# A change to a kernel

A Trainium2 kernel in raw Bass. Each change is traced through the code before it is run; then its result is given, and at the end why.

## The inputs

The reference program's inputs, by name, type and shape:

~~~text
x: float32 [3125, 64]
src: int32 [103125]
dst: int32 [103125]
edge_attr_32: float32 [103125, 32]
edge_attr_64: float32 [103125, 64]
edge_type_200: int32 [103125]
edge_weight: float32 [103125]
node_vec: float32 [3125]
L0_gnn_rel_emb: float32 [2, 200, 64]
L0_gnn_w_loop: float32 [2, 64, 64]
L0_gnn_w_fwd: float32 [2, 64, 64]
L0_gnn_w_bwd: float32 [2, 64, 64]
L1_gnn_msg_w1: float32 [2, 96, 64]
L1_gnn_msg_b1: float32 [2, 64]
L1_gnn_msg_w2: float32 [2, 64, 64]
L1_gnn_msg_b2: float32 [2, 64]
L1_gnn_upd_w1: float32 [128, 64]
L1_gnn_upd_b1: float32 [64]
L1_gnn_upd_w2: float32 [64, 64]
L1_gnn_upd_b2: float32 [64]
L2_gnn_init_w: float32 [64, 128]
L2_gnn_init_b: float32 [128]
L2_gnn_te_w1: float32 [128, 128]
L2_gnn_te_b1: float32 [128]
L2_gnn_te_w2: float32 [128, 128]
L2_gnn_te_b2: float32 [128]
L2_gnn_gat_w0: float32 [128, 256]
L2_gnn_att_src0: float32 [8, 32]
L2_gnn_att_dst0: float32 [8, 32]
L2_gnn_gat_b0: float32 [256]
L2_gnn_adj_w0: float32 [128, 256]
L2_gnn_adj_b0: float32 [256]
L2_gnn_bn_g0: float32 [256]
L2_gnn_bn_b0: float32 [256]
L2_gnn_gat_w1: float32 [256, 256]
L2_gnn_att_src1: float32 [8, 32]
L2_gnn_att_dst1: float32 [8, 32]
L2_gnn_gat_b1: float32 [256]
L2_gnn_adj_w1: float32 [256, 256]
L2_gnn_adj_b1: float32 [256]
L2_gnn_bn_g1: float32 [256]
L2_gnn_bn_b1: float32 [256]
L2_gnn_gat_w2: float32 [256, 128]
L2_gnn_att_src2: float32 [8, 16]
L2_gnn_att_dst2: float32 [8, 16]
L2_gnn_gat_b2: float32 [128]
L2_gnn_adj_w2: float32 [256, 128]
L2_gnn_adj_b2: float32 [128]
L2_gnn_bn_g2: float32 [128]
L2_gnn_bn_b2: float32 [128]
L2_gnn_out_w: float32 [128, 64]
L2_gnn_out_b: float32 [64]
L3_gnn_WQ: float32 [64, 64]
L3_gnn_bQ: float32 [64]
L3_gnn_WK: float32 [64, 64]
L3_gnn_bK: float32 [64]
L3_gnn_WE: float32 [64, 64]
L3_gnn_bE: float32 [64]
L3_gnn_WV: float32 [64, 64]
L3_gnn_bV: float32 [64]
~~~

## The kernel

This version passes the check below. Parts that the changes do not touch are left out, as marked.

~~~python
from contextlib import ExitStack
import numpy as np
import concourse.bass as bass
from concourse import mybir
F32 = mybir.dt.float32
I32 = mybir.dt.int32
BF16 = mybir.dt.bfloat16
ALU = mybir.AluOpType
ACT = mybir.ActivationFunctionType
AX = mybir.AxisListType
P = 128
N, E, DIM = 3125, 103125, 64
NB = -(-N // P)
NP = NB * P
GROUP = 4
GE = GROUP * P
PAIR = 2
BATCH = PAIR * GROUP
TURN_STEPS = 8
TURNS = -(-((E + NB * (P - 1)) // P) // (TURN_STEPS * BATCH))
STEPS = TURNS * TURN_STEPS
TILES = STEPS * BATCH
KT = -(-TILES // P)
# ... lines 24 to 27 left out
LEVELS = [(size, TURNS * sum(sizes.count(size) for sizes in SIZES)) for size in (8, 4, 2, 1)]
# ... lines 29 to 38 left out
HALF_REL = 100
HEADS = 8
PARTS = 3
RING, TWO = 4, 2
FAR = -1.0e30
CHUNK = 512
SPAN = 4
SPANS = [(b, min(SPAN, NB - b)) for b in range(0, NB, SPAN)]
ds = bass.ds
class Mem:
    pass
def build(nc, a, out):
    m = Mem()
    m.norms = 0
    with ExitStack() as ctx:
        def sb(name, shape, dt=F32):
            return ctx.enter_context(nc.sbuf_tensor(name, shape, dt))
        def dram(name, shape, dt=F32):
            return nc.dram_tensor(name, shape, dt, kind="Internal").ap()
        m.dst_rows = dram("dst_rows", [NTP, P])
        m.rel_rows = dram("rel_rows", [NTP, P])
# ... lines 60 to 65 stand in the diff
        m.node_count = dram("node_count", [NP, 1])
        m.node_start = dram("node_start", [NP, 1])
        m.x_table = dram("x_table", [NP, DIM])
        m.pre_table = dram("pre_table", [NP, 2 * DIM])
        m.xw_table = dram("xw_table", [NP, 272])
        m.xw_table2 = dram("xw_table2", [NP, 144])
        m.ident = sb("ident", [P, P])
        m.iota_row = sb("iota_row", [P, P])
        m.iota_col = sb("iota_col", [P, 1])
        m.ones = sb("ones", [P, P])
        m.src_i = sb("src_i", [P, NTP], I32)
        m.dst_l = sb("dst_l", [P, NTP])
        m.w_fwd = sb("w_fwd", [P, NTP])
        m.w_bwd = sb("w_bwd", [P, NTP])
        m.run_end = sb("run_end", [P, NTP])
        m.unsorted = sb("unsorted", [1, 1], I32)
        m.late = sb("late", [P, KT])
        m.blk_col = sb("blk_col", [P, KT])
        m.first_col = sb("first_col", [P, KT], I32)
        m.first_tab = sb("first_tab", [1, TURNS * TURN_BLOCKS], I32)
# ... lines 86 to 88 left out
        m.ps = [ctx.enter_context(nc.psum_tensor(f"bank{i}", [P, 512], F32)) for i in range(8)]
# ... lines 90 to 105 left out
        with ExitStack() as c:
            def cb(name, shape, dt=F32):
                return c.enter_context(nc.sbuf_tensor(name, shape, dt))
# ... lines 109 to 114 left out
            for layer in range(3):
                gat_tables(nc, m, a, layer, cur)
                gat_pass(nc, m, layer)
                gat_nodes(nc, m, a, layer, cur, nxt)
# ... lines 119 to 131 left out
class Stage:
    def __init__(self, nc, name):
        self.nc, self.name, self.stack, self.sems = nc, name, ExitStack(), []
    def sem(self, name):
        s = self.nc.alloc_semaphore(f"{self.name}_{name}")
        self.sems.append(s)
        return s
    def pair(self, name):
        return [self.sem(f"{name}_{q}") for q in range(2)]
    def sb(self, name, shape, dt=F32):
        return self.stack.enter_context(self.nc.sbuf_tensor(f"{self.name}_{name}", shape, dt))
    def pair_sb(self, name, shape, dt=F32):
        return [self.sb(f"{name}_{q}", shape, dt) for q in range(2)]
# ... lines 145 to 151 left out
def spread(ap, count):
    return ap.unsqueeze(2).to_broadcast([ap.shape[0], ap.shape[1], count])
def repeat(ap, count):
    return ap.unsqueeze(1).to_broadcast([ap.shape[0], count, ap.shape[1]])
def constants(nc, m):
    with Stage(nc, "const") as st:
        made = st.sem("const_made")
        zeroed = st.sem("ident_zeroed")
        with nc.Block() as block:
            @block.gpsimd
            def _(pool):
                pool.iota(m.iota_row[:, :], [[1, P]], base=0, channel_multiplier=0,
                          allow_small_or_imprecise_dtypes=True).then_inc(made, 1)
                pool.iota(m.iota_col[:, :], [[1, 1]], base=0, channel_multiplier=1,
# ... lines 166 to 173 left out
def group_tables(nc, m, a):
    with Stage(nc, "groups") as st:
        loaded, cast, counted, totals = st.sem("dst_loaded"), st.sem("dst_cast"), st.sem("counted"), st.sem("totals")
        step, idx_made, placed, turned = st.sem("step"), st.sem("ids_made"), st.sem("groups_placed"), st.sem("blocks_turned")
# ... lines 178 to 180 left out
        first = st.sb("first_edge", [P, NB + 1])
# ... lines 182 to 185 left out
        SEG = len(LEVELS) * NB
        count, begin = st.sb("count", [P, SEG]), st.sb("begin", [P, SEG])
# ... lines 188 to 193 left out
        ids, limit, offset = (slots[:, i, :] for i in range(3))
# ... lines 195 to 197 left out
        def tables():
            for tab, rows in ((m.block_tab, blk_ps), (m.first_tab, first_ps)):
                groups = tab[0:1, :].rearrange("o (t s) -> o t s", s=HALF_BLOCKS)
                for i, t in enumerate(range(0, 2 * TURNS, CUT)):
                    size = min(CUT, 2 * TURNS - t)
                    tiles = rows[i][0:1, 0:size * HALF].rearrange("o (t c) -> o t c", t=size)
                    at = 0
                    for r in range(HALF_TURN):
                        tile = r * BATCH
                        for z in SIZES[r]:
                            yield groups[:, t:t + size, at:at + 1], tiles[:, :, tile:tile + 1]
                            at, tile = at + 1, tile + z
        with nc.Block() as block:
# ... lines 211 to 215 left out
            def _(dve):
                n = [0]
                def then(ins):
                    n[0] += 1
                    ins.then_inc(step, 1)
                    dve.wait_ge(step, n[0])
# ... lines 222 to 282 left out
            def _(pe):
# ... lines 284 to 286 left out
                for t, rows in ((m.blk_col, blk_ps), (clip, first_ps)):
                    for k in range(KT):
                        at = k % GROUP * P
                        ins = pe.transpose(rows[k // GROUP][0:1, at:at + P], t[:, k:k + 1], m.ident[:, :])
                ins.then_inc(turned, 1)
def edge_columns(nc, m, a):
    with Stage(nc, "cols") as st:
        gathered = st.sem("edges_gathered")
        ready, turned, kept, wrote = st.sem("rows_ready"), st.sem("turned"), st.sem("kept"), st.sem("rows_written")
        step = st.sem("step")
# ... lines 297 to 299 left out
        src, dst, rel = (st.sb(n, [P, KT, P]) for n in ("src", "dst", "rel"))
        wf, wb, end, run = (st.sb(n, [P, KT, P]) for n in ("wf", "wb", "end", "run"))
        tmp = st.sb("tmp", [P, KT, P])
        count, counted = st.sb("count", [P, P]), st.sem("counted")
        COLUMNS = [(k, min(SPAN, KT - k)) for k in range(0, KT, SPAN)]
        with nc.Block() as block:
            @block.sync
            def _(sp):
                sp.wait_ge(ready, 1)
                for rows, tile in ((m.dst_rows, dst), (m.rel_rows, rel), (m.run_rows, run)):
                    sp.dma_start(rows.rearrange("(k p) e -> p k e", p=P), tile[:, :, :]).then_inc(wrote, 16)
# ... lines 311 to 325 left out
            def _(dve):
                n = [0]
                def then(ins):
                    n[0] += 1
                    ins.then_inc(step, 1)
                    dve.wait_ge(step, n[0])
# ... lines 332 to 394 left out
def sort_edges(nc, m, a):
    with Stage(nc, "sort") as st:
        loaded, cast, zeroed, cleared = st.sem("loaded"), st.sem("cast"), st.sem("zeroed"), st.sem("cleared")
        picked, spread_out, row_made, matched, earlier = (st.sem(s) for s in ("picked", "diagonal", "row", "matched", "earlier"))
# ... lines 399 to 409 left out
        diag, same, before = st.sb("diag", [ER, ER]), st.sb("same", [ER, ER]), st.sb("before", [ER, ER])
        base, total, within, new = (st.sb(s, [ER, 1]) for s in ("base", "total", "within", "new"))
# ... lines 412 to 417 left out
        with nc.Block() as block:
            @block.sync
            def _(sp):
                with sp.If(is_unsorted(sp, m) > 0):
# ... lines 422 to 428 left out
                    with sp.Fori(0, EC) as c:
                        sp.wait_ge(delivered, c + 1)
                        sp.dma_start(at32[:, :].unsqueeze(1), attr32[:, ds(c, 1), :]).then_inc(attr_in, 16)
                        sp.dma_start(at64[:, :].unsqueeze(1), attr64[:, ds(c, 1), :]).then_inc(attr_in, 16)
            @block.gpsimd
            def _(pool):
                def at(index):
                    return bass.IndirectOffsetOnAxis(ap=index, axis=0)
                with pool.If(is_unsorted(pool, m) > 0):
# ... lines 438 to 443 left out
                    with pool.Fori(0, EC) as c:
                        pool.wait_ge(picked, c * 2 + 2)
                        pool.sem_inc(passed, 1)
                        pool.indirect_dma_start(base[:, :], None, m.node_count, at(index[:, :])).then_inc(got, 16)
                        pool.wait_ge(renewed, c + 1)
                        pool.sem_inc(passed, 1)
                        pool.indirect_dma_start(m.node_count, at(index[:, :]), new[:, :], None).then_inc(counted, 16)
# ... lines 451 to 454 left out
                    with pool.Fori(0, EC) as c:
                        pool.wait_ge(chosen, c * 2 + 2)
                        pool.sem_inc(passed, 1)
                        pool.indirect_dma_start(base[:, :], None, m.node_start, at(index[:, :])).then_inc(found, 16)
# ... lines 459 to 461 left out
                        pool.indirect_dma_start(m.sorted_edges, at(pos_i[:, 0:1]), value[:, :], None).then_inc(rows_sent, 16)
                        pool.indirect_dma_start(m.sorted_attr_32, at(pos_i[:, 0:1]), at32[:, :], None).then_inc(attr_sent, 16)
                        pool.indirect_dma_start(m.sorted_attr_64, at(pos_i[:, 0:1]), at64[:, :], None).then_inc(attr_sent, 16)
# ... lines 465 to 468 left out
            def _(dve):
                with dve.If(is_unsorted(dve, m) > 0):
# ... lines 471 to 500 left out
                    with dve.Fori(0, EC) as c:
                        dve.wait_ge(delivered, c + 1)
                        dve.tensor_copy(index[:, :], edges[:, ds(c, 1), 1]).then_inc(chosen, 1)
                        dve.tensor_copy(value[:, :].unsqueeze(1), edges[:, ds(c, 1), :]).then_inc(chosen, 1)
# ... lines 505 to 518 left out
class Step:
# ... lines 520 to 525 left out
    def at(self, per, plus):
# ... lines 527 to 531 left out
    def of(self, ring):
        return self.r % ring
    def total(self, per, plus):
        return self.at(per * TURN_STEPS, per * self.r + plus)
    def count(self, per, plus):
        return self.at(per * (TURN_STEPS // RING), per * (self.r // RING) + plus)
    def before(self, weights, plus=0, lag=0):
        ahead, r = divmod(self.r - lag, TURN_STEPS)
        return self.at(sum(weights), sum(weights) * ahead + sum(weights[:r]) + plus)
    def loaded(self, weights):
        return self.at(sum(weights[self.q::RING]), sum(weights[self.q:self.r + 1:RING]))
# ... lines 543 to 546 left out
    def step(self):
        return ds(self.total(1, 0), 1)
def pipeline(eng, *parts):
    last = max(part[0] for part in parts)
    early = max([part[0] + part[2] for part in parts if len(part) > 2], default=0)
    head = -(-max(last, early) // TURN_STEPS) * TURN_STEPS
    def at(times):
        for t in times:
            for lag, part, *count in parts:
                if 0 <= t - lag < (count[0] if count else STEPS):
                    part(Step(None, t - lag))
    at(range(head))
    with eng.Fori(head // TURN_STEPS, TURNS) as turn:
        for r in range(TURN_STEPS):
            for lag, part, *count in parts:
                if not count:
                    part(Step(turn, r - lag))
    at(range(STEPS, STEPS + last))
def in_turn(first, second):
    for i in range(len(SPANS) + 1):
        if i < len(SPANS):
            first(i, *SPANS[i])
        if i:
            second(i - 1, *SPANS[i - 1])
def blocks_by_two(eng, part):
    with eng.Fori(0, NB // 2) as t:
        for q in range(2):
            part(t * 2 + q if q else t * 2, q)
    if NB % 2:
        part(NB - 1, 0)
def ring_sb(st, name, size, shape, dt=F32):
    return [st.sb(f"{name}_{q}", shape, dt) for q in range(size)]
def ring_sem(st, name, size):
    return [st.sem(f"{name}_{q}") for q in range(size)]
def wait_past(eng, sem, value):
    if not isinstance(value, int) or value > 0:
        eng.wait_ge(sem, value)
def blocks_of(nc, eng, m, n, with_last=False):
    more = BLOCKS_OF[n.r - 1] if with_last else 0
    groups = ds(n.before(BLOCKS_OF, -more), more + n.blocks)
    _, ids = nc.values_load_multi_w_load_instructions(m.block_tab[0:1, groups], engines=[eng.engine], min_val=0, max_val=NB - 1,
                                                        skip_runtime_bounds_check_because="group_tables makes them in range")
    return ids
class Gather:
    def __init__(self, nc, m, st, table, width):
        self.m, self.table = m, table
        self.rows = ring_sb(st, "rows", RING, [P, BATCH, width])
        self.index = ring_sb(st, "index", RING, [P, BATCH], I32)
        self.index_made = st.sem("index_made")
        self.gathered = ring_sem(st, "gathered", RING)
        self.passed = st.sem("passed")
    def bring_index(self, act):
        def part(n):
            wait_past(act, self.gathered[n.q], n.count(16 * BATCH, 0))
            act.activation(self.index[n.q][:, :], self.m.src_i[:, n.items()], ACT.Copy).then_inc(self.index_made, 1)
        return part
    def program(self, pool, used):
        def gather(n):
# ... lines 605 to 607 left out
            for j in range(BATCH):
                pool.indirect_dma_start(self.rows[n.q][:, j, :], None, self.table,
                                        bass.IndirectOffsetOnAxis(ap=self.index[n.q][:, j:j + 1], axis=0))\
                    .then_inc(self.gathered[n.q], 16)
        pipeline(pool, (0, gather))
    def wait(self, eng, n):
        eng.wait_ge(self.gathered[n.q], n.count(16 * BATCH, 16 * BATCH))
class Hot:
    def __init__(self, m, st, ring):
        self.m, self.ring = m, ring
        self.half = ring_sb(st, "hot_half", RING, [P, BATCH, P], BF16)
        self.full = ring_sb(st, "hot", ring, [P, BATCH, P])
        self.hot_in = ring_sem(st, "hot_in", RING)
# ... lines 621 to 623 left out
    def load(self, sp):
        def part(n):
            q = n.q
            sp.wait_ge(self.widened, n.total(1, 1))
            sp.dma_start(self.half[q][:, :, :].rearrange("p b e -> p (b e)").unsqueeze(1), self.m.edge_hots[:, n.step(), :])\
              .then_inc(self.hot_in[q], 16)
        return part
    def widen(self, act, summed, sums):
        def part(n):
            q = n.q
            act.wait_ge(self.hot_in[q], n.count(16, 16))
            wait_past(act, summed, n.before(sums, 0, self.ring - 1))
            act.activation(self.full[n.of(self.ring)][:, :, :], self.half[q][:, :, :], ACT.Copy).then_inc(self.widened, 1)
        return part
    def wait(self, eng, n):
        eng.wait_ge(self.widened, n.total(1, RING + 1))
def sum_groups(pe, n, hot, msg, banks, width, summed):
    for g, tiles in enumerate(n.groups):
        for j in tiles:
            ins = pe.matmul(place(banks, g, width), hot[:, j, :], msg[:, j, 0:width], start=j == tiles[0], stop=j == tiles[-1])
    ins.then_inc(summed, 1)
def add_groups(nc, dve, m, n, banks, width, added):
    for g, b in enumerate(blocks_of(nc, dve, m, n)):
        dve.wait_ge(added, n.before(BLOCKS_OF, g + 1))
        dst = m.acc[:, ds(b, 1), 0:width]
        dve.tensor_tensor(dst, dst, place(banks, g, width).unsqueeze(1), ALU.add).then_inc(added, 1)
def wait_added(eng, n, added):
    wait_past(eng, added, n.before(BLOCKS_OF, 1, 1))
def place(banks, g, width):
    each = CHUNK // width
    return banks[g // each][:, g % each * width:(g % each + 1) * width]
def compgcn_pass(nc, m, a, layer, table):
# ... lines 656 to 672 stand in the diff
            minus_row = st.sb("minus_row", [P, 1])
# ... lines 674 to 679 stand in the diff
            @block.gpsimd
            def _(pool):
                g.program(pool, comp_made)
            @block.sync
            def _(sp):
                def load_ids(n):
# ... lines 686 to 692 stand in the diff
                    sp.dma_start(dst[q][:, :], m.dst_rows[n.tiles(), :].rearrange("g e -> (g e)").partition_broadcast(P))\
                      .then_inc(dst_in[q], 16)
                def store_hots(n):
                    q = n.q
                    sp.wait_ge(hot_made, n.total(1, 1))
                    sp.dma_start(m.edge_hots[:, n.step(), :], half[n.q][:, :, :].rearrange("p b e -> p (b e)").unsqueeze(1))\
# ... lines 699 to 712 stand in the diff
                    q = n.q
                    act.wait_ge(dst_in[q], n.count(16, 16))
                    wait_past(act, dhot_out[q], n.count(16, 0))
                    act.activation(dhot[q][:, :], dst[q][:, :], ACT.Abs, bias=minus_row[:, 0:1]).then_inc(dst_far, 1)
                    act.wait_ge(dst_far, n.total(1, RING + 1))
                    act.activation(dhot[q][:, :], dhot[q][:, :], ACT.Relu, scale=-1.0, bias=m.ones[:, 0:1]).then_inc(dst_hot, 1)
                def widen(n):
# ... lines 720 to 730 stand in the diff
            @block.vector
# ... lines 732 to 739 stand in the diff
                    wait_past(dve, hot_out[n.q], n.count(16, 0))
# ... lines 741 to 779 stand in the diff
                    q = n.of(TWO)
                    if first:
                        pe.wait_ge(hot_wide, n.total(1, RING + 1))
                    else:
                        hot.wait(pe, n)
# ... lines 785 to 793 stand in the diff
        product, stored, written = st.sem("product"), st.sem("stored"), st.sem("written")
        w_agg, w_loop = st.sb("w_agg", [P, DIM]), st.sb("w_loop", [DIM, DIM])
        tall, tall_x = st.pair_sb("tall", [P, SPAN * P]), st.pair_sb("tall_x", [DIM, SPAN * P])
        agg_t, x_t, res = m.ps[0:2], m.ps[2:4], m.ps[4:6]
        with nc.Block() as block:
            @block.sync
            def _(sp):
                sp.dma_start(w_agg[0:DIM, :], a["L0_gnn_w_fwd"][layer]).then_inc(loaded, 16)
                sp.dma_start(w_agg[DIM:P, :], a["L0_gnn_w_bwd"][layer]).then_inc(loaded, 16)
                sp.dma_start(w_loop[:, :], a["L0_gnn_w_loop"][layer]).then_inc(loaded, 16)
                if layer == 0:
                    for i, (b, size) in enumerate(SPANS):
                        sp.wait_ge(stored, i + 1)
                        sp.dma_start(m.x_table[b * P:(b + size) * P, :].rearrange("(i p) d -> p i d", p=P), y[:, b:b + size, :])\
                          .then_inc(written, 16)
                    sp.wait_ge(written, 16 * len(SPANS))
            @block.vector
            def _(dve):
                for i, (b, size) in enumerate(SPANS):
                    dve.wait_ge(turned, i + 1)
                    if i >= 2:
# ... lines 815 to 840 left out
            def _(act):
                def keep(i, b, size):
# ... lines 843 to 845 left out
                    act.activation(tall[i % 2][:, 0:size * P], agg_t[i % 2][:, 0:size * P], ACT.Copy).then_inc(agg_kept, 1)
# ... lines 847 to 851 left out
def residual_norm(nc, m, y):
    with Stage(nc, f"norm{m.norms}") as st:
        m.norms += 1
        step, rooted = st.sem("step"), st.sem("rooted")
# ... lines 856 to 858 left out
        with nc.Block() as block:
            @block.vector
            def _(dve):
                n = [0]
                def then(ins):
                    n[0] += 1
                    ins.then_inc(step, 1)
                    dve.wait_ge(step, n[0])
# ... lines 867 to 877 left out
            def _(act):
                act.wait_ge(step, 7)
                act.activation(var[:, :], var[:, :], ACT.Sqrt).then_inc(rooted, 1)
def project_nodes(nc, m, name, parts, tile, table, table_width):
    width = DIM * len(parts)
    each = CHUNK // width
    with Stage(nc, name) as st:
# ... lines 885 to 887 left out
        tall = st.pair_sb("tall", [DIM, SPAN * P])
        turn_ps, res = m.ps[0:2], [m.ps[2:4], m.ps[4:6]]
        with nc.Block() as block:
            @block.sync
            def _(sp):
                for i, (weight, shift) in enumerate(parts):
                    part = slice(i * DIM, (i + 1) * DIM)
                    sp.dma_start(w[:, part], weight).then_inc(loaded, 16)
                    sp.dma_start(bias[:, part], shift.partition_broadcast(P)).then_inc(loaded, 16)
# ... lines 897 to 913 left out
            def _(pe):
# ... lines 915 to 920 left out
                def products(i, b, size):
# ... lines 922 to 924 left out
                    for k in range(size):
                        at = k % each * width
# ... lines 927 to 932 left out
            def _(act):
                for i, (b, size) in enumerate(SPANS):
# ... lines 935 to 937 left out
                    act.activation(tall[i % 2][:, 0:size * P], turn_ps[i % 2][0:DIM, 0:size * P], ACT.Copy).then_inc(kept, 1)
# ... lines 939 to 942 left out
def load_attr(nc, sp, m, attr, sorted_attr, tile, turned, loaded, *more):
    def load(source):
        def part(n):
            q = n.q
            _, firsts = nc.values_load_multi_w_load_instructions(m.first_tab[0:1, ds(n.before(BLOCKS_OF), n.blocks)],
                                                                 engines=[sp.engine], min_val=0, max_val=E - SIZES[n.r][-1] * P,
                                                                 skip_runtime_bounds_check_because="group_tables makes them in range")
            sp.wait_ge(turned, n.total(1, 1))
            for tiles, e in zip(n.groups, firsts):
                e = nc.s_assert_within(e, 0, E - len(tiles) * P, skip_runtime_bounds_check_because="group_tables limits them by group")
                sp.dma_start(tile[q][:, tiles.start:tiles.stop, :],
                             source[ds(e, len(tiles) * P), :].rearrange("(j p) d -> p j d", p=P)).then_inc(loaded[q], 16)
        return part
# ... lines 956 to 959 left out
def message_pass(nc, m, a):
    HID, ED = 2 * DIM, 32
    with Stage(nc, "msg") as st:
        g = Gather(nc, m, st, m.pre_table, HID)
        hot = Hot(m, st, TWO)
        w_zeroed, w_loaded, attr_loaded = st.sem("w_zeroed"), st.sem("w_loaded"), ring_sem(st, "attr_loaded", RING)
        turned, evacuated, edge_part = st.sem("turned"), st.sem("evacuated"), st.sem("edge_part")
        pre_made, msg_made = st.sem("pre"), st.sem("msg")
# ... lines 968 to 972 left out
        msg = st.pair_sb("msg_s", [P, BATCH, HID + 1])
        turn_ps, time_ps, edge_ps, sum_ps = m.ps[0], m.ps[1], [m.ps[2:4], m.ps[4:6]], m.ps[6:8]
# ... lines 975 to 979 left out
        EACH = CHUNK // (HID + 1)
# ... lines 981 to 987 left out
        with nc.Block() as block:
# ... lines 989 to 992 left out
            def _(sp):
# ... lines 994 to 1000 left out
                sp.dma_start(ang[:, 0:N], a["node_vec"].partition_broadcast(P)).then_inc(node_in, 16)
# ... lines 1002 to 1004 left out
                for tile, name in ((b_in, "init_b"), (b1, "te_b1"), (b2, "te_b2")):
                    sp.dma_start(tile[:, :], a["L2_gnn_" + name].unsqueeze(1)).then_inc(node_in, 16)
# ... lines 1007 to 1009 left out
            def _(act):
                def keep(n):
# ... lines 1012 to 1014 left out
                    act.activation(attr_t[q][:, :], turn_ps[:, 0:PAIR * P], ACT.Copy).then_inc(evacuated, 1)
                def rectify(n):
# ... lines 1017 to 1019 left out
                    act.activation(msg[q][:, :, 0:HID], pre[q][:, :, :], ACT.Relu).then_inc(msg_made, 1)
                def wave(n):
                    part = chunk_of(n)
                    act.wait_ge(angled, n.total(7, 7))
                    act.activation(rnd[:, part], ang[:, part], ACT.Sin).then_inc(sined, 1)
# ... lines 1025 to 1036 left out
            def _(dve):
                def preactivations(n):
                    q = n.of(TWO)
                    dve.wait_ge(edge_part, n.total(1, TWO + 1))
                    dve.wait_ge(msg_made, n.total(1, 1))
                    g.wait(dve, n)
                    for i in range(PAIR):
                        part = slice(i * GROUP, (i + 1) * GROUP)
# ... lines 1045 to 1047 left out
                def adds(n):
                    ids = blocks_of(nc, dve, m, n)
# ... lines 1050 to 1056 left out
                def angles(n):
                    part, done = chunk_of(n), n.total(7, 0)
# ... lines 1059 to 1074 left out
                for q in range(TWO):
                    dve.memset(msg[q][:, :, HID:HID + 1], 1.0).then_inc(msg_made, 1)
# ... lines 1077 to 1081 left out
            def _(pe):
# ... lines 1083 to 1097 left out
                def sums(n):
                    q = n.of(TWO)
                    hot.wait(pe, n)
                    pe.wait_ge(msg_made, n.total(1, TWO + 1))
                    for k, groups in enumerate(SHARES[n.r]):
                        s = sum(SUMS[:n.r]) + k - TWO
                        wait_past(pe, added, n.at(TURN_BLOCKS, upto[s] + 1 - (TURN_BLOCKS if s < 0 else 0)))
# ... lines 1105 to 1123 left out
def message_nodes(nc, m, a):
    with Stage(nc, "msg_nodes") as st:
# ... lines 1126 to 1132 left out
        y, both = st.sb("y", [P, NB, DIM]), st.sb("both", [P, NB, P])
# ... lines 1134 to 1144 left out
        with nc.Block() as block:
            @block.sync
            def _(sp):
                sp.dma_start(w2[:, :], a["L1_gnn_msg_w2"].rearrange("l i o -> (l i) o")).then_inc(loaded, 16)
                sp.dma_start(b2[:, :], a["L1_gnn_msg_b2"][0].partition_broadcast(P)).then_inc(loaded, 16)
                sp.dma_start(b2b[:, :], a["L1_gnn_msg_b2"][1].partition_broadcast(P)).then_inc(loaded, 16)
                sp.dma_start(w_u1[:, :], a["L1_gnn_upd_w1"]).then_inc(loaded, 16)
                sp.dma_start(w_u2[:, :], a["L1_gnn_upd_w2"]).then_inc(loaded, 16)
                sp.dma_start(b_u1[:, :], a["L1_gnn_upd_b1"].unsqueeze(1)).then_inc(loaded, 16)
                sp.dma_start(b_u2[:, :], a["L1_gnn_upd_b2"].partition_broadcast(P)).then_inc(loaded, 16)
# ... lines 1155 to 1219 left out
            def _(act):
                def keep(i, b, size):
# ... lines 1222 to 1224 left out
                    act.activation(tall[i % 2][:, 0:size * P], t_ps[i % 2][:, 0:size * P], ACT.Copy).then_inc(kept, 1)
                def keep_joined(i, b, size):
# ... lines 1227 to 1229 left out
                    act.activation(both_t[i % 2][:, 0:size * P], bt_ps[:, 0:size * P], ACT.Copy).then_inc(joined_kept, 1)
# ... lines 1231 to 1238 left out
def diffusion_embed(nc, m, a, cur):
    with Stage(nc, "embed") as st:
# ... lines 1241 to 1243 left out
        with nc.Block() as block:
# ... lines 1245 to 1248 left out
            def _(dve):
                for i, (b, size) in enumerate(SPANS):
                    dve.wait_ge(product, i + 1)
                    part = cur[:, 0, b * P:(b + size) * P]
                    dve.tensor_tensor(part, part, o_ps[i % 2][:, 0:size * P], ALU.add).then_inc(stored, 1)
            @block.scalar
            def _(act):
                for i, (b, size) in enumerate(SPANS):
# ... lines 1257 to 1259 left out
                    act.activation(tall[i % 2][:, 0:size * P], t_ps[i % 2][0:DIM, 0:size * P], ACT.Copy).then_inc(kept, 1)
# ... lines 1261 to 1283 left out
def activate(act, m, layer, cur, counted):
    ot = gat_shape(layer - 1)[1] // P
    def part(i, b, size):
# ... lines 1287 to 1291 left out
def gat_tables(nc, m, a, layer, cur):
    kt, c, wide, full, both = gat_columns(layer)
    width = HEADS * c
    with Stage(nc, f"gat_tab{layer}") as st:
        loaded, folded, padded, active = st.sem("loaded"), st.sem("folded"), st.sem("padded"), st.sem("active")
        product, kept, terms, written, step = (st.sem(s) for s in ("product", "kept", "terms", "written", "step"))
# ... lines 1298 to 1304 left out
        with nc.Block() as block:
            @block.sync
            def _(sp):
                for k in range(kt):
                    sp.dma_start(w[:, k, 0:width], a[f"L2_gnn_gat_w{layer}"][k * P:(k + 1) * P, :]).then_inc(loaded, 16)
# ... lines 1310 to 1319 left out
            def _(dve):
                n = [0]
                def then(ins):
                    n[0] += 1
                    ins.then_inc(step, 1)
                    dve.wait_ge(step, n[0])
                dve.memset(m.acc[:, :, 0:wide].rearrange("p b (h e) -> p b h e", h=HEADS)[:, :, :, c:c + 1], 1.0).then_inc(padded, 1)
                dve.wait_ge(loaded, 16 * (kt + 2))
                for k in range(kt):
                    for i in range(2):
                        at = width + HEADS * i
# ... lines 1331 to 1333 left out
                for b in range(NB):
                    dve.wait_ge(kept, b + 1)
                    dve.tensor_copy(m.acc[:, b, wide:both], m.ps[b % DEEP][:, width:width + 2 * HEADS]).then_inc(terms, 1)
# ... lines 1337 to 1340 left out
                for k in range(PARTS):
                    part = m.dst_parts[:, :, k, :]
# ... lines 1343 to 1371 left out
def gat_pass(nc, m, layer):
    _, c, wide, full, both = gat_columns(layer)
    ROWS, MOST = BATCH * HEADS, max(BLOCKS_OF)
    with Stage(nc, f"gat{layer}") as st:
        table = m.xw_table if c == 32 else m.xw_table2
        gather, hots = Gather(nc, m, st, table, full), Hot(m, st, RING)
        rows, hot = gather.rows, hots.full
        took, packed, turn_passed = st.sem("took"), st.sem("packed"), st.sem("turn_passed")
        runs_in, dhot_in = ring_sem(st, "runs_in", RING), ring_sem(st, "dhot_in", RING)
# ... lines 1381 to 1386 left out
        msg_made, summed = st.sem("msg_made"), st.sem("summed")
        msg = ring_sb(st, "msg_s", TWO, [P, BATCH, wide])
# ... lines 1389 to 1399 left out
        turn_ps, back_ps, pick_ps, row_ps, sum_ps, e_ps, own_ps = m.ps[0], m.ps[1], m.ps[2], m.ps[3], m.ps[4:6], m.ps[6], m.ps[7]
# ... lines 1401 to 1405 left out
        with nc.Block() as block:
# ... lines 1407 to 1410 left out
            def _(sp):
                def load_runs(n):
                    sp.wait_ge(scanned, n.total(1, 1))
                    sp.dma_start(runs[n.q][:, :], m.run_rows[n.tiles(), :]
                                 .unsqueeze(1).to_broadcast([BATCH, HEADS, P])).then_inc(runs_in[n.q], 16)
                def load_dhot(n):
                    q = n.q
                    sp.wait_ge(dst_rows, n.total(1, 1))
                    sp.dma_start(dhot[q][:, :].unsqueeze(1), m.dst_hots[:, n.step(), :]).then_inc(dhot_in[q], 16)
# ... lines 1420 to 1424 left out
            def _(act):
                def bring(n):
                    q = n.of(TWO)
                    ids = blocks_of(nc, act, m, n)
# ... lines 1429 to 1436 left out
                    act.activation(ends[q][:, :, HEADS:HEADS + 1], m.run_end[:, n.items()].unsqueeze(2), ACT.Copy).then_inc(flagged, 1)
                def pack(n):
                    gather.wait(act, n)
# ... lines 1440 to 1455 left out
            def _(dve):
# ... lines 1457 to 1478 left out
                def maxima(n):
                    q = n.of(TWO)
                    view = pick_ps[:, 0:BATCH * (HEADS + 1)].rearrange("p (b h) -> p b h", b=BATCH)
                    first = n.turn is None and n.total(1, 0) == 0
                    ids = blocks_of(nc, dve, m, n, not first)
# ... lines 1484 to 1530 left out
                def messages(n):
# ... lines 1532 to 1553 left out
                def adds_early(n):
                    ids = earlier or blocks_of(nc, dve, m, n)
# ... lines 1556 to 1558 left out
                def adds_late(n):
                    ids = earlier or blocks_of(nc, dve, m, n)
# ... lines 1561 to 1578 left out
            def _(pe):
# ... lines 1580 to 1614 left out
                def sums(half):
                    def part(n):
# ... lines 1617 to 1632 left out
def gat_nodes(nc, m, a, layer, cur, nxt):
# ... lines 1634 to 1637 left out
    with Stage(nc, f"gat_nodes{layer}") as st:
        loaded, step, inverted, staged = st.sem("loaded"), st.sem("step"), st.sem("inverted"), st.sem("staged")
# ... lines 1640 to 1752 left out
def attention_tables(nc, m, a):
    parts = [(a[f"L3_gnn_W{k}"], a[f"L3_gnn_b{k}"]) for k in "KVQ"]
    with Stage(nc, "att_tab") as st:
        kvq, rest, step = st.sb("kvq", [P, NB, 3 * DIM]), st.sb("rest", [P, NB, DIM]), st.sem("step")
# ... lines 1757 to 1767 left out
def attention_pass(nc, m, a):
# ... lines 1769 to 1771 left out
    with Stage(nc, "att") as st:
        g = Gather(nc, m, st, m.pre_table, 2 * DIM)
        hot = Hot(m, st, TWO)
# ... lines 1775 to 1778 left out
        msg_made, summed, added = st.sem("msg"), st.sem("summed"), st.sem("added")
# ... lines 1780 to 1786 left out
        msg = st.pair_sb("msg_s", [P, BATCH, DIM])
        turn_ps, e_ps, edge_ps, row_ps, sum_ps = m.ps[0], m.ps[1], m.ps[2:4], m.ps[4:6], m.ps[6:8]
        by_item = lambda bank: bank[:, :].rearrange("p (b d) -> p b d", d=DIM)
        powers = e_ps[:, 0:BATCH * HEADS]
        with nc.Block() as block:
# ... lines 1792 to 1795 left out
            def _(sp):
# ... lines 1797 to 1801 left out
                for i in range(2):
                    part = slice(i * DIM, (i + 1) * DIM)
# ... lines 1804 to 1822 left out
            def _(dve):
# ... lines 1824 to 1840 left out
                def messages(n):
# ... lines 1842 to 1847 left out
                def adds(n):
# ... lines 1849 to 1858 left out
            def _(pe):
# ... lines 1860 to 1875 left out
                def rows(n):
                    q = n.of(TWO)
                    ids = blocks_of(nc, pe, m, n)
# ... lines 1879 to 1886 left out
                def sums(n):
# ... lines 1888 to 1918 left out
    for step in range(STEPS):
# ... lines 1920 to 1934 left out
~~~

## The check

Each version is built for the chip and then run in the instruction-level simulator with its race detector on. The run must end, and the outputs must be finite and agree with the reference within bounds. A version can fail by a data race, a semaphore race, a deadlock, NaN or inf, wrong values, a read of memory that it has not written, or a refusal by the build. The simulator fills memory that was never written with NaN and refuses most reads of bytes that still belong to an earlier tile.

## Change 1, to the kernel above

~~~diff
--- before.py
+++ after.py
@@ -60,6 +60,7 @@
         m.run_rows = dram("run_rows", [NTP, P])
         m.edge_hots = dram("edge_hots", [P, STEPS, BATCH * P], BF16)
         m.dst_hots = dram("dst_hots", [P, STEPS, BATCH * P], BF16)
+        m.next_rows = dram("next_rows", [P, STEPS, BATCH * DIM])
         m.sorted_edges = dram("sorted_edges", [E, 4], I32)
         m.sorted_attr_32 = dram("sorted_attr_32", [E, 32])
         m.sorted_attr_64 = dram("sorted_attr_64", [E, DIM])
@@ -656,17 +657,20 @@
     first = layer == 0
     with Stage(nc, f"gcn{layer}") as st:
         g = Gather(nc, m, st, table, DIM)
-        rel_loaded, ids_loaded = st.sem("rel_loaded"), ring_sem(st, "ids_loaded", RING)
-        rel_hot, rel_rows = st.sem("rel_hot"), st.sem("rel_rows")
+        rel_in = ring_sem(st, "rel_in", RING)
         comp_made, msg_made = st.sem("comp"), st.sem("msg")
         summed, added = st.sem("summed"), st.sem("added")
-        rel = st.sb("rel", [HALF_REL, DIM])
-        ids = ring_sb(st, "ids", RING, [HALF_REL, BATCH * P])
-        rhot = st.pair_sb("rhot", [HALF_REL, BATCH * P])
         msg = st.pair_sb("msg_s", [P, BATCH, 2 * DIM])
-        rel_ps, sum_ps, iota = m.ps[0:2], m.ps[2:4], m.ps[6][:, 0:P]
-        comp = [m.ps[4 + q][:, :].rearrange("p (b d) -> p b d", b=BATCH) for q in range(TWO)]
+        sum_ps, comp, iota = m.ps[4:6], m.ps[6][:, :].rearrange("p (b d) -> p b d", b=BATCH), m.ps[7][:, 0:P]
         if first:
+            rel_loaded, rel_hot, rel_rows = st.sem("rel_loaded"), st.sem("rel_hot"), st.sem("rel_rows")
+            taken, next_out = st.sem("taken"), ring_sem(st, "next_out", RING)
+            rel = st.sb("rel", [HALF_REL, 2 * DIM])
+            ids, rhot = ring_sb(st, "ids", RING, [HALF_REL, BATCH * P]), st.pair_sb("rhot", [HALF_REL, BATCH * P])
+            coming = ring_sb(st, "coming", RING, [P, BATCH, DIM])
+            rel_ps = [m.ps[2 * q:2 * q + 2] for q in range(TWO)]
+            EACH = CHUNK // (2 * DIM)
+            rel_at = lambda q, i, l: rel_ps[q][i][:, :].rearrange("p (b d) -> p b d", b=EACH)[:, :, l * DIM:(l + 1) * DIM]
             iota_put, negated, hot_made, hot_wide = st.sem("iota_put"), st.sem("negated"), st.sem("hot_made"), st.sem("hot_wide")
             dst_in, dst_far, dst_hot = ring_sem(st, "dst_in", RING), st.sem("dst_far"), st.sem("dst_hot")
             hot_out, dhot_out = ring_sem(st, "hot_out", RING), ring_sem(st, "dhot_out", RING)
@@ -674,6 +678,7 @@
             half, wide = ring_sb(st, "hot_half", RING, [P, BATCH, P], BF16), ring_sb(st, "hot", TWO, [P, BATCH, P])
             dst, dhot = ring_sb(st, "dst", RING, [P, BATCH * P]), ring_sb(st, "dhot", RING, [P, BATCH * P], BF16)
         else:
+            coming = ring_sb(st, "coming", RING, [P, BATCH, DIM])
             hot = Hot(m, st, TWO)
             wide = hot.full
         with nc.Block() as block:
@@ -686,7 +691,7 @@
                     q = n.q
                     sp.wait_ge(rel_hot, n.total(1, 1))
                     sp.dma_start(ids[q][:, :], m.rel_rows[n.tiles(), :].rearrange("g e -> (g e)")
-                                 .partition_broadcast(HALF_REL)).then_inc(ids_loaded[q], 16)
+                                 .partition_broadcast(HALF_REL)).then_inc(rel_in[q], 16)
                 def load_dst(n):
                     q = n.q
                     sp.wait_ge(dst_far, n.total(1, 1))
@@ -699,14 +704,23 @@
                       .then_inc(hot_out[n.q], 16)
                     sp.wait_ge(dst_hot, n.total(1, 1))
                     sp.dma_start(m.dst_hots[:, n.step(), :], dhot[q][:, :].unsqueeze(1)).then_inc(dhot_out[q], 16)
-                sp.dma_start(rel[:, :], a["L0_gnn_rel_emb"][layer, 0:HALF_REL, :]).then_inc(rel_loaded, 16)
+                    sp.wait_ge(taken, n.total(1, 1))
+                    sp.dma_start(m.next_rows[:, n.step(), :], coming[q][:, :, :].rearrange("p b d -> p (b d)").unsqueeze(1))\
+                      .then_inc(next_out[q], 16)
+                def load_rows(n):
+                    q = n.q
+                    sp.wait_ge(comp_made, n.total(1, 1))
+                    sp.dma_start(coming[q][:, :, :].rearrange("p b d -> p (b d)").unsqueeze(1), m.next_rows[:, n.step(), :])\
+                      .then_inc(rel_in[q], 16)
                 if first:
+                    for l in range(2):
+                        sp.dma_start(rel[:, l * DIM:(l + 1) * DIM], a["L0_gnn_rel_emb"][l, 0:HALF_REL, :]).then_inc(rel_loaded, 16)
                     pipeline(sp, (0, load_ids), (0, load_dst), (3, store_hots))
                     for q in range(RING):
-                        sp.wait_ge(hot_out[q], 16 * len(range(q, STEPS, RING)))
-                        sp.wait_ge(dhot_out[q], 16 * len(range(q, STEPS, RING)))
+                        for out in (hot_out[q], dhot_out[q], next_out[q]):
+                            sp.wait_ge(out, 16 * len(range(q, STEPS, RING)))
                 else:
-                    pipeline(sp, (0, load_ids), (0, hot.load(sp)))
+                    pipeline(sp, (0, load_rows), (0, hot.load(sp)))
             @block.scalar
             def _(act):
                 def edge_to_dst(n):
@@ -720,11 +734,17 @@
                     act.wait_ge(hot_made, n.total(1, 1))
                     wait_past(act, summed, n.total(1, -1))
                     act.activation(wide[n.of(TWO)][:, :, :], half[n.q][:, :, :], ACT.Copy).then_inc(hot_wide, 1)
+                def take(n):
+                    act.wait_ge(rel_rows, n.total(1, 1))
+                    wait_past(act, next_out[n.q], n.count(16, 0))
+                    for i in range(TWO):
+                        ins = act.activation(coming[n.q][:, i * EACH:(i + 1) * EACH, :], rel_at(n.of(TWO), i, 1), ACT.Copy)
+                    ins.then_inc(taken, 1)
                 if first:
                     act.sem_inc(dst_far, RING)
                     act.sem_inc(hot_wide, RING)
                     act.wait_ge(negated, 1)
-                    pipeline(act, (0, g.bring_index(act)), (0, edge_to_dst), (1, widen))
+                    pipeline(act, (0, g.bring_index(act)), (0, edge_to_dst), (1, take), (1, widen))
                 else:
                     hot.start(act)
                     pipeline(act, (0, g.bring_index(act)), (2, hot.widen(act, summed, ONCE)))
@@ -732,8 +752,8 @@
             def _(dve):
                 def relation_hot(n):
                     q = n.of(TWO)
-                    dve.wait_ge(ids_loaded[n.q], n.count(16, 16))
-                    dve.wait_ge(rel_rows, n.total(1, 1))
+                    dve.wait_ge(rel_in[n.q], n.count(16, 16))
+                    wait_past(dve, rel_rows, n.total(1, -1))
                     dve.tensor_scalar(rhot[q][:, :], ids[n.q][:, :], m.iota_col[0:HALF_REL, 0:1], None, ALU.is_equal)\
                         .then_inc(rel_hot, 1)
                 def edge_hot(n):
@@ -741,39 +761,49 @@
                     dve.wait_ge(hot_wide, n.total(1, 1))
                     dve.tensor_tensor(half[n.q][:, :, :], repeat(iota, BATCH), spread(m.dst_l[:, n.items()], P), ALU.is_equal)\
                         .then_inc(hot_made, 1)
+                def compose(n):
+                    wait_past(dve, msg_made, n.total(2, 0))
+                    g.wait(dve, n)
+                    if first:
+                        dve.wait_ge(rel_rows, n.total(1, 1))
+                        for i in range(TWO):
+                            part = slice(i * EACH, (i + 1) * EACH)
+                            ins = dve.tensor_tensor(comp[:, part, :], g.rows[n.q][:, part, :], rel_at(n.of(TWO), i, 0), ALU.mult)
+                    else:
+                        dve.wait_ge(rel_in[n.q], n.count(16, 16))
+                        ins = dve.tensor_tensor(comp, g.rows[n.q][:, :, :], coming[n.q][:, :, :], ALU.mult)
+                    ins.then_inc(comp_made, 1)
                 def messages(n):
                     q = n.of(TWO)
-                    dve.wait_ge(rel_rows, n.total(1, TWO + 1))
-                    g.wait(dve, n)
-                    dve.tensor_tensor(comp[q], g.rows[n.q][:, :, :],
-                                      rel_ps[q][:, :].rearrange("p (b d) -> p b d", b=BATCH), ALU.mult)\
-                        .then_inc(comp_made, 1)
+                    compose(n)
                     dve.wait_ge(comp_made, n.total(1, RING + 1))
                     wait_past(dve, summed, n.total(1, -1))
                     for i, w in ((0, m.w_fwd), (1, m.w_bwd)):
-                        dve.tensor_tensor(msg[q][:, :, i * DIM:(i + 1) * DIM], comp[q],
+                        dve.tensor_tensor(msg[q][:, :, i * DIM:(i + 1) * DIM], comp,
                                           spread(w[:, n.items()], DIM), ALU.mult).then_inc(msg_made, 1)
                 def adds(n):
                     dve.wait_ge(summed, n.total(1, 1))
                     add_groups(nc, dve, m, n, [sum_ps[n.of(TWO)]], 2 * DIM, added)
                 dve.memset(m.acc[:, :, :], 0.0).then_inc(added, 1)
-                dve.sem_inc(rel_hot, RING)
                 dve.sem_inc(comp_made, RING)
                 if first:
+                    dve.sem_inc(rel_hot, RING)
                     dve.tensor_copy(iota, m.iota_row[:, :]).then_inc(iota_put, 1)
                     dve.tensor_single_scalar(minus_row[:, :], m.iota_col[:, :], -1.0, ALU.mult).then_inc(negated, 1)
                     dve.wait_ge(iota_put, 1)
                     pipeline(dve, (0, relation_hot), (0, edge_hot), (1, messages), (3, adds))
                 else:
-                    pipeline(dve, (0, relation_hot), (1, messages), (3, adds))
+                    pipeline(dve, (1, messages), (3, adds))
             @block.tensor
             def _(pe):
                 def relation_rows(n):
                     q = n.of(TWO)
                     pe.wait_ge(rel_hot, n.total(1, RING + 1))
                     pe.wait_ge(comp_made, n.total(1, RING - 1))
+                    wait_past(pe, taken, n.total(1, -1))
                     for j in range(BATCH):
-                        ins = pe.matmul(rel_ps[q][:, j * DIM:(j + 1) * DIM], rhot[q][:, j * P:(j + 1) * P], rel[:, :],
+                        at = j % EACH * 2 * DIM
+                        ins = pe.matmul(rel_ps[q][j // EACH][:, at:at + 2 * DIM], rhot[q][:, j * P:(j + 1) * P], rel[:, :],
                                         start=True, stop=True)
                     ins.then_inc(rel_rows, 1)
                 def sums(n):
@@ -785,9 +815,11 @@
                     pe.wait_ge(msg_made, n.total(2, 2))
                     wait_added(pe, n, added)
                     sum_groups(pe, n, wide[q], msg[q], [sum_ps[q]], 2 * DIM, summed)
-                pe.sem_inc(rel_rows, TWO)
-                pe.wait_ge(rel_loaded, 16)
-                pipeline(pe, (0, relation_rows), (2, sums))
+                if first:
+                    pe.wait_ge(rel_loaded, 32)
+                    pipeline(pe, (0, relation_rows), (2, sums))
+                else:
+                    pipeline(pe, (2, sums))
 def compgcn_nodes(nc, m, a, layer, x, y):
     with Stage(nc, f"gcn_nodes{layer}") as st:
         loaded, turned, agg_kept, x_kept = st.sem("loaded"), st.sem("turned"), st.sem("agg_kept"), st.sem("x_kept")
~~~

### Trace

1. The diff, hunk by hunk.
 - DRAM `next_rows` [128, STEPS, 512] F32 is added.
 - Setup: `ids_loaded` becomes `rel_in`. `rel` widens to [100, 128]. `coming` is a ring of four [128, 8, 64]. `rel_ps` becomes banks 0-1 and 2-3, `sum_ps` 4-5, `comp` the single bank 6, `iota` bank 7. `taken` and `next_out` are new.
 - SP: `load_ids` signals `rel_in`. `store_hots` also stores `coming`. `load_rows` is added for layer 1, and two `rel` loads replace one.
 - ACT: `take` copies half of the relation product into `coming`.
 - DVE: `relation_hot` loses the offset on `rel_rows`, `compose` is added, and `comp` has one buffer.
 - PE: `relation_rows` writes 128 columns per tile and waits on `taken`. The `rel_rows` pre-increment goes, and layer 1 runs only `sums`.

2. Sizes. (103125 + 25*127)/128 gives 830 tiles. With 64 tiles a turn, TURNS = 13, STEPS = 104 and TILES = 832. EACH = 512/128 = 4. Tile j = 3 writes bank `[0]` columns 384..511, j = 4 writes bank `[1]` columns 0..127, and j = 7 ends at 511. `rhot` is [100, 128] per tile and `rel` is [100, 128], so the output is [128, 128]. Each matmul has `start=True, stop=True`. The Trainium skill's PSUM page says a start clears bits but not data, and nothing accumulates here, so earlier tiles survive.

3. Does `rel` arrive whole? Two DMAs add 16 each, and PE executes `pe.wait_ge(rel_loaded, 32)`. Both halves have landed at the full count.

4. Reuse of `rel_ps` by PE. At s = 0 and s = 1 the value `n.total(1, -1)` is -1 or 0, so the `taken` wait is skipped. At s = 2 `taken` must be 1, which is take(0). `comp_made` must be 2+3 = 5, and with the initial 4 that is compose(0). At s = 50 the waits name take and compose 0..48, and at s = 103 they name 0..101. Both readers of the pair being overwritten have finished.

5. `rhot` and `ids`. relation_hot(2) waits for `rel_rows` 1, so relation_rows(0) has read `rhot[0]`. Removing the pre-increment of 2 matches removing the +2. load_ids(4) waits for `rel_hot` 5, the initial 4 plus relation_hot(0). This closes.

6. `comp` in one bank. compose(s) runs `wait_past(dve, msg_made, n.total(2, 0))`: at s = 1 it needs 2, both products of step 0. Its own readers wait for `comp_made` s+5, meaning compose(s) is complete. The two halves in layer 0 signal only on the second, and ScalarE/VectorE queues are strict FIFO in the PSUM page. Layer 0 passes one SBUF input and one PSUM input, and layer 1 passes two SBUF inputs starting at partition 0. The operands are legal.

7. Who reads `rel_ps` now, and on which engines? compose on DVE:
 `dve.wait_ge(rel_rows, n.total(1, 1))` then `tensor_tensor(comp[:, part, :], ..., rel_at(n.of(TWO), i, 0), ALU.mult)`.
 take on ACT:
 `act.wait_ge(rel_rows, n.total(1, 1))` then `activation(coming[...], rel_at(n.of(TWO), i, 1), ACT.Copy)`.
 At s = 0 both are released by `rel_rows` = 1. DVE reads banks 0 then 1, columns 0..63 of each 128. ACT reads banks 0 then 1, columns 64..127 of each 128. All 128 partitions, hence all four quadrants, are shared.

8. Could something else order the two? compose also waits for the gather and for `msg_made`. take also waits for `next_out[q]`. Neither names the other: `taken` is awaited by SP and PE only, and `comp_made` in the printed lines by DVE, PE, SP, with pool receiving it for the gather. An indirect path is needed. ACT's `edge_to_dst(1)` precedes take(0) and waits on `dst_in[1]` and `dst_out`-type counts, not on compose(0). DVE's `edge_hot(1)` waits `hot_wide` 2, satisfied by the initial 4. At s = 50, compose(50) is preceded by edge_hot(51), which needs nothing on ACT past widen(47), so take(50) is not implied. In the other direction take(50) follows widen(49), which needs `hot_made` 50 and summed 48, so compose(50) is not implied. The two reads remain unordered at every step.

9. Is a read against a read harmless? Their columns are disjoint and neither writes `rel_ps`, so as a byte overlap nothing races. The PSUM page, however, includes ScalarE read with VectorE read: disjoint columns of one bank and quadrant still raise `PSUM_COLLISION`, and colliding readers can get wrong data. Its rule is a semaphore by bank and quadrant. The kernel's own `gat_tables` has the guarded form, with `dve.wait_ge(kept, b + 1)` before DVE reads `m.ps[b % DEEP]`. The ACT side there is omitted, so this is only a hint. The suspicion stays open as an unordered bank conflict.

10. `coming` in layer 0. take(4) waits for `next_out[0]` = 16, the store of step 0. store_hots(s) waits `taken` s+1. take's two copies are in FIFO order and the last signals. At the end SP waits 16*26 on every `next_out[q]`. Layer 1 therefore reads DRAM that has been fully written: all 104 steps are stored with the same [128, 1, 512] shape.

11. `coming` in layer 1. load_rows(4) needs `comp_made` 5, so compose(0) has finished with slot 0. compose(s) waits for `rel_in[q]` 16*(s//4)+16. Each slot has its own semaphore, and slot reuse keeps two loads from filling one count. `hot` and the gather keep their waits.

12. Deadlock? At trip t, PE relation_rows(t) needs takes up to t-2, and ACT reaches take(t-2) in trip t-1. take(t-1) needs relation_rows(t-1), which PE issues before sums(t-3), and the store of t-5, made in SP trip t-2. SP store(t-3) needs take(t-3), from ACT trip t-2. messages(t-1) needs sums(t-3), from PE trip t-1, which needs adds through t-5, from DVE trip t-2. Every dependence points backwards or earlier in the trip. In the drain, take(103) runs at t = 104 and the store of 103 at t = 106. No cycle appears.

13. Other banks. `sum_ps` is written by PE and read by DVE under `summed` and `added`. Banks 6 and 7 belong to DVE alone. `coming` costs 4*8*64*4 = 8 KiB per partition. The full SBUF total cannot be formed, and the ring sizes around it are modest.

14. Weighing. Counts, ring reuse, the DRAM handoff and liveness close. What remains is ACT and DVE reading the same two banks from one `rel_rows` release. It is unordered from the first step of layer 0, before any output exists. The overlap in time needs the gather to be ready near take, which many of 104 steps can offer. The remaining doubt is whether the detector treats read with read as a bank conflict. The forecast is a PSUM bank conflict between `compose` and `take`.

Verdict before the run: it fails with a data race (chance of passing: 36 in 100).

### Result

The version failed with a data race.

~~~text
PsumBankConflict: PSUM bank conflict (core 0): DVE READ(bank0) and the earlier Activation READ(bank0) both use PSUM bank 0, partitions 0-31, and nothing orders them: the earlier instruction is Activation instruction #7 and engine DVE is only synchronized with Activation instructions through #1.
Prior Instruction I-1430 : ACT Activation wait:S[gcn0_rel_rows]>=1 out=[dt.float32@gcn0_coming_0_set:[[512, 128], [1, 256]]] in=[dt.float32@bank0_set+64:[[512, 128], [128, 4], [1, 64]], 0, 1, 0] func=ActivationFunctionType.Copy 
Current Instruction I-1744 : DVE TensorTensor wait:S[gcn0_rel_rows]>=1 out=[dt.float32@bank6_set:[[512, 128], [1, 256]]] in=[dt.float32@gcn0_rows_0_set:[[512, 128], [1, 256]], dt.float32@bank0_set:[[512, 128], [128, 4], [1, 64]]] op=AluOpType.mult 
~~~

## Trying a fix

Step 7 names it: `take`'s read of bank 0 from column 64 (I-1430) and `compose`'s from column 0 (I-1744) both wait for `rel_rows` 1, and neither waits for the other. The DVE needs `taken`, which ACT signals after both copies, before it reads the pair.

~~~diff
--- before.py
+++ after.py
@@ -767,4 +767,5 @@
                     if first:
                         dve.wait_ge(rel_rows, n.total(1, 1))
+                        dve.wait_ge(taken, n.total(1, 1))
                         for i in range(TWO):
                             part = slice(i * EACH, (i + 1) * EACH)
~~~

`compose(s)` now follows `take(s)`; `take(s+2)` follows `compose(s)` through `relation_rows(s+2)`, so the shared banks are ordered both ways. The new risk is a cycle, but `take(s)` needs `rel_rows` s+1 and the store of s-4, neither of which needs `compose(s)`. Only ACT raises `taken`, so its counts stay ordered. A fault later in layer 0 or in layer 1's handoff could still have been hidden. Chance of passing: 88 in 100.

The patched version passed the check.

The pass confirms that the added wait on `taken` closes the conflict and brings no cycle; it was not run on a chip. The patch cures the fault; what it gives up is that `compose(s)` may run beside or ahead of `take(s)`. The wait on `rel_rows` in `compose` and PE's own wait on `taken` are now implied by other waits. No other printed place needs mending.

## Why change 1 failed

The deciding rule stands in the Trainium skill's page "PSUM — Partial Sum Buffer": two engines may not use one bank and quadrant at once, reads and disjoint columns included. Before the change the DVE was the only reader of `rel_ps`, and PE's writes were ordered against it by `rel_rows` and `comp_made`.

On a chip, reads that overlap in time would do harm: the same page measured `PSUM_COLLISION` and mostly wrong data for a ScalarE read with a VectorE read. This kernel on a chip is not run.

The trace in hindsight. Steps 7 to 9 decided it. One slip: step 8 says `edge_to_dst` waits on "`dst_out`-type counts"; the printed semaphore is `dhot_out`, and the function also waits on `dst_far`. In `edge_to_dst(1)` the `dhot_out` wait is skipped because its value is 0, and `dst_far` is raised by ACT itself; in later steps `dhot_out` reaches back to `compose` of earlier steps, not the same one, so the finding stands. Step 9 leans on a `gat_tables` guard whose ACT side is left out, and calls it only a hint. The run settles the doubt in step 14: the detector does count two reads. The patched version's pass agrees with step 12, that the waits close without a cycle, and no second fault was hidden.

To carry over. When a change gives a PSUM bank a second reader on another engine, look for a wait, or a chain of waits, between the two readers; a shared wait on the producer does not order them, and disjoint columns in one bank and quadrant do not excuse it.
